# A change to a kernel

A Trainium2 kernel in raw Bass. Each change is traced through the code before it is run; then its result is given, and at the end why.

## The inputs

From the reference program:

~~~python
kernel_name = 'mk_gnn_preln_d2_gnn_r32_d9e01e'
~~~

The reference program's inputs, by name, type and shape:

~~~text
x: float32 [3125, 64]
src: int32 [103125]
dst: int32 [103125]
edge_attr_16: float32 [103125, 16]
edge_type_8: int32 [103125]
edge_weight1: float32 [103125, 1]
L0_gnn_weight: float32 [8, 64, 64]
L0_gnn_h_bias: float32 [64]
L0_gnn_loop_weight: float32 [64, 64]
L1_gnn_weights: float32 [5, 64, 128]
L1_gnn_biases: float32 [5, 64]
L1_gnn_edge_ws: float32 [5, 128, 16]
L1_gnn_edge_bs: float32 [5, 128]
L1_gnn_atts: float32 [5, 2, 128]
~~~

## The kernel

This version passes the check below. Parts that the changes do not touch are left out, as marked.

~~~python
from contextlib import ExitStack, contextmanager
import concourse.bass as bass
from concourse import mybir
ALU = mybir.AluOpType
ACT = mybir.ActivationFunctionType
AX = mybir.AxisListType.X
F32 = mybir.dt.float32
BF16 = mybir.dt.bfloat16
I32 = mybir.dt.int32
U16 = mybir.dt.uint16
P = 128
N, D = 3125, 64
NB = (N + P - 1) // P
NPAD = NB * P
# ... lines 15 to 17 left out
R = 8
EF = 16
LAYERS, HEADS = 5, 2
# ... lines 21 to 27 left out
G = 8
NG = 104
NT = NG * G
# ... lines 31 to 38 stand in the diff
NRB = NT // RB
W_PAY = EF + 4
ACC = 98
PER_BANK = 5
BANK = 512
NBANK = NB // PER_BANK
EA1 = EF + 1
XC = HEADS * D + 2 * HEADS
LB = 8
LH = LB // 2
# ... lines 49 to 55 left out
class Order:
    def __init__(self, eng, sem):
        self.eng, self.sem, self.base, self.n = eng, sem, 0, 0
    def step(self, ins):
        self.n += 1
        ins.then_inc(self.sem, 1)
    def settle(self):
        self.eng.wait_ge(self.sem, self.base + self.n)
    def link(self, ins):
        self.step(ins)
        self.settle()
    @contextmanager
    def loop(self, count, per):
        base, n = self.base, self.n
        with self.eng.Fori(0, count) as i:
            self.base, self.n = base + n + i * per, 0
            yield i
            assert self.n == per, (self.n, per)
        self.base, self.n = base, n + count * per
def build_gnn(nc, x, src, dst, edge_attr_16, edge_type_8, edge_weight1, L0_gnn_weight, L0_gnn_h_bias,
              L0_gnn_loop_weight, L1_gnn_weights, L1_gnn_biases, L1_gnn_edge_ws, L1_gnn_edge_bs, L1_gnn_atts, out):
    def dram(name, shape, dt=F32):
        return nc.dram_tensor(name, shape, dt, kind="Internal").ap()
# ... lines 79 to 88 left out
    tab1 = dram("tab1", [NPAD, HEADS * D])
    with ExitStack() as ctx:
        def sb(name, shape, dt=F32, where=ctx):
            return where.enter_context(nc.sbuf_tensor(name, shape, dt))
        def sem(name):
            return ctx.enter_context(nc.semaphore(name))
        ps = ctx.enter_context(nc.psum_tensor("ps", [P, 8, BANK], F32))
# ... lines 96 to 102 stand in the diff
        gate2 = sb("gate2", [P, 1])
        gate_act = sb("gate_act", [P, 2])
        x_res = sb("x_res", [P, NB, D])
# ... lines 106 to 112 stand in the diff
        var = sb("var", [P, NB])
        w_ext = sb("w_ext", [D, LAYERS, XC])
# ... lines 115 to 121 stand in the diff
            part_i = sb("part_i", [GE, 2, KE * TE], I32, prep)
            rows16 = sb("rows16", [GE, 2, KE * TE], U16, prep)
            edge_c = sb("edge_c", [TE, 6, GE, KE], F32, prep)
            lo_hot = sb("lo_hot", [TE, BUF3, KE, P], BF16, prep)
# ... lines 126 to 128 left out
            same = sb("same", [TE, BUF3, KE, TE], BF16, prep)
            payload = sb("payload", [TE, BUF3, KE * W_PAY], F32, prep)
            snap = sb("snap", [P, BUF3, KE + 1, NB], F32, prep)
            picked = sb("picked", [TE, KE, NB], F32, prep)
# ... lines 133 to 138 stand in the diff
            first = sb("first", [P, NB], F32, prep)
            has = sb("has", [P, NB], F32, prep)
            spare_row = sb("spare_row", [P, NB], F32, prep)
            before16 = sb("before16", [P, P], BF16, prep)
            ones16 = sb("ones16", [P, 1], BF16, prep)
            zeros16 = sb("zeros16", [P, BANK], BF16, prep)
# ... lines 145 to 160 stand in the diff
        head_run = sb("head_run", [NG, GS], BF16)
        head_neg = sb("head_neg", [NG, GS], BF16)
        tail_neg = sb("tail_neg", [NG, GS], BF16)
        row_flags = sb("row_flags", [P, 3, P])
        carry_row = sb("carry_row", [P, P])
        carry_col = sb("carry_col", [P, P])
# ... lines 167 to 176 stand in the diff
            edge_bias = sb("edge_bias", [P, LAYERS], F32, zero)
# ... lines 178 to 187 stand in the diff
                keep_back = sb("keep_back", [NG, GS], BF16, early)
                tail_run = sb("tail_run", [NG, GS], BF16, early)
                lo_i = sb("lo_i", [P, TC, P], I32, early)
# ... lines 191 to 219 stand in the diff
        pe_steps = sem("pe_steps")
        pool_steps = sem("pool_steps")
# ... lines 222 to 241 left out
        pos_ready = sem("pos_ready")
        back_in = [sem(f"back_in{q}") for q in range(2)]
# ... lines 244 to 250 stand in the diff
        hT_ready = sem("hT_ready")
        w0_in = sem("w0_in")
# ... lines 253 to 260 left out
        tab0_out = [sem(f"tab0_out{q}") for q in range(2)]
        tab0_staged = sem("tab0_staged")
# ... lines 263 to 273 left out
        ea_turned_ready = sem("ea_turned_ready")
        ce_done = sem("ce_done")
# ... lines 276 to 281 stand in the diff
        hots_out = [sem(f"hots_out{q}") for q in range(2)]
        hots_in = [sem(f"hots_in{q}") for q in range(LB // 2)]
# ... lines 284 to 292 left out
        tab1_out = sem("tab1_out")
# ... lines 294 to 296 left out
        s_src_ready = sem("s_src_ready")
# ... lines 298 to 308 left out
        stats_ready = sem("stats_ready")
        stats_out = sem("stats_out")
# ... lines 311 to 313 left out
        ea_in = [sem(f"ea_in{q}") for q in range(2)]
# ... lines 315 to 328 left out
        tab0_rows = tab0.rearrange("n (r d) -> (n r) d", d=D)
        tab0_blocks = tab0.rearrange("(b p) c -> b p c", p=P)
        ring_rows = ring[:].rearrange("p (t c) -> p t c", c=P)
# ... lines 332 to 337 left out
        def acc_all(c0, c1):
            return ps[:, 0:NBANK, 0:PER_BANK * ACC].rearrange("p k (b c) -> p k b c", c=ACC)[:, :, :, c0:c1]
        @block.gpsimd
        def _(pool):
# ... lines 342 to 354 left out
            nc.gpsimd.memset(x_res[:, NFULL, :], 0.0).then_inc(consts_ready, 1)
            pool.wait_ge(init_out, 48)
            def arrived(semaphore, value):
                pool.wait_ge(semaphore, value)
                order.settle()
                order.step(nc.gpsimd.tensor_tensor(gate[:], gate[:], gate[:], ALU.add))
            with order.loop(GE // BUF3, BUF3) as i:
                for q in range(BUF3):
                    arrived(pos_ready, i * BUF3 + q + 1)
                    for k in range(KE):
                        pool.indirect_dma_start(
                            slots, bass.IndirectOffsetOnAxis(ap=pos[:, q, k:k + 1], axis=0),
                            payload[:, q, k * W_PAY:(k + 1) * W_PAY], None).then_inc(scat[q], 16)
# ... lines 368 to 385 stand in the diff
                    pool.indirect_dma_start(
                        fill_dram, bass.IndirectOffsetOnAxis(ap=start_row[:, b:b + 1], axis=0),
# ... lines 388 to 400 stand in the diff
            sp.dma_start(edge_i[:, 1, :], src.rearrange("(g k) -> g k", g=GE)).then_inc(edges_in, 16)
            sp.dma_start(edge_i[:, 2, :], edge_type_8.rearrange("(g k) -> g k", g=GE)).then_inc(edges_in, 16)
# ... lines 403 to 405 left out
            sp.dma_start(x_res[:, 0:NFULL, :], nodes_in[0]).then_inc(x_in, 16)
            sp.dma_start(x_res[0:NREST, NFULL, :], nodes_in[1]).then_inc(x_in, 16)
            sp.wait_ge(empty_ready, 1)
            sp.dma_start(slots.rearrange("(p r c) w -> p r (c w)", p=P, c=4),
                         empty_slots[:].rearrange("p c w -> p (c w)").unsqueeze(1)
                         .to_broadcast([P, SL // (4 * P), 4 * W_PAY])).then_inc(init_out, 16)
            sp.dma_start(fill_dram[0:SL].rearrange("(p a r) c -> p a (r c)", p=P, r=FILL_ROWS),
                         empty_fill[:].rearrange("p r c -> p (r c)").unsqueeze(1)
                         .to_broadcast([P, SL // P // FILL_ROWS, FILL_ROWS * 4])).then_inc(init_out, 16)
# ... lines 415 to 450 left out
            with nc.allow_non_contiguous_dma(reason="small weights, turned"):
                sp.dma_start(edge_bias[:], L1_gnn_edge_bs.rearrange("l c -> c l")).then_inc(w1_in, 16)
                for h in range(HEADS):
# ... lines 454 to 459 left out
                    sp.dma_start(edge_w[h * EA1 + EF:(h + 1) * EA1, :, :],
                                 L1_gnn_edge_bs[:, h * D:(h + 1) * D].unsqueeze(0)).then_inc(w1_in, 16)
# ... lines 462 to 466 left out
            sp.dma_start(whole, lo16[:, 0:NT // P, :]).then_inc(keys_out, 16)
            sp.dma_start(left, lo16[0:NT % P, NT // P, :]).then_inc(keys_out, 16)
            with nc.allow_non_contiguous_dma(reason="the slots beside each row"):
                sp.dma_start(keys[1:NG, 0:1], keys[0:NG - 1, GS:GS + 1]).then_inc(keys_in, 16)
                sp.dma_start(keys[0:NG - 1, GS + 1:GS + 2], keys[1:NG, 1:2]).then_inc(keys_in, 16)
            def load_features(turns, i, j):
                sp.wait_ge(ea_used, turns * TURN + j + 1)
                sp.dma_start(ea_in_sb[:, j % 2, :],
                             ea_dram[:, bass.ds(i * (TURN * G * EF) + j * G * EF, G * EF)]).then_inc(ea_in[j % 2], 16)
# ... lines 476 to 479 left out
            with sp.Fori(0, NIT) as i:
                for j in range(TURN):
                    sp.wait_ge(hots_made, i * TURN + j + 1)
                    sp.dma_start(lo_in_sb[:, j % 2, :], lo_rows[bass.ds(i * TURN + j, 1)].rearrange("o s -> (o s)")
                                 .partition_broadcast(P)).then_inc(lo_in[j % 2], 16)
                    load_features(i, i, j)
            sp.wait_ge(hots_out[0], 16 + 32 * (NG // 2))
            sp.wait_ge(hots_out[1], 16 + 32 * (NG // 2))
# ... lines 488 to 493 stand in the diff
                                     lohot_dram[bass.ds(i * LB + 2 * q, 2)].rearrange("g p s -> p g s")
                                     ).then_inc(hots_in[q], 16)
                        sp.dma_start(hi_hot_n[:, pair, :],
                                     hihot_dram[bass.ds(i * LB + 2 * q, 2)].rearrange("g p s -> p g s")
# ... lines 498 to 502 left out
            sp.dma_start(out[0:NFULL * P].rearrange("(b p) d -> p b d", p=P), x_res[:, 0:NFULL, :]).then_inc(out_done, 16)
            sp.dma_start(out[NFULL * P:N], x_res[0:NREST, NFULL, :]).then_inc(out_done, 16)
            sp.wait_ge(out_done, 32)
        @block.tensor
        def _(pe):
# ... lines 508 to 556 left out
            def arrived(semaphore, value, b):
                pe.wait_ge(semaphore, value)
                nc.tensor.matmul(bank(b, P, 1), zeros[:, 0:P], zeros[:, 0:1], start=True, stop=True)
# ... lines 560 to 581 left out
            def zero_acc(waits):
                pe.wait_ge(acc_read, waits)
                for k in range(NBANK):
                    mm = nc.tensor.matmul(bank(k, P, PER_BANK * ACC), zeros[:, 0:P], zeros[:, 0:PER_BANK * ACC],
                                          start=True, stop=True)
# ... lines 587 to 600 stand in the diff
                        tile_off[0:1, bass.ds(i * (TURN * G) + j * G, G)], engines=[mybir.EngineType.PE],
                        min_val=0, max_val=(NBANK - 1) * BANK + (PER_BANK - 1) * ACC)
                    pe.wait_ge(sums_ready, turn * TURN + j + 1)
# ... lines 604 to 610 stand in the diff
            pe.wait_ge(tab0_staged, NB)
            for l in range(LAYERS):
# ... lines 613 to 630 left out
            pe.wait_ge(keys_ready, 1)
# ... lines 632 to 638 stand in the diff
                    if n >= 2:
                        arrived(hT_ready, (l + 1) * len(NODE_BATCHES) + n - 1, 5 + n % 2)
# ... lines 641 to 653 left out
                with pe.Fori(0, NG // LB) as i:
                    for q in range(LB):
                        if q % 2 == 0:
                            pe.wait_ge(hots_in[q // 2], l * (32 * (NG // LB)) + i * 32 + 32)
                        pe.wait_ge(sj_read, l * NG + i * LB + q + 1 + LH)
# ... lines 659 to 679 left out
                arrived(wcopied, l * HEADS + HEADS, 0)
                for k in range(NBANK):
# ... lines 682 to 688 stand in the diff
                    if n >= 8 and n % 4 == 0:
                        arrived(sumsT_ready, l * SB + n // 4 - 1, 5 + (n // 4) % 2)
                    mm = nc.tensor.transpose(bank(5 + (n // 4) % 2, HEADS * EA1, P, (n % 4) * P),
                                             sums[:, n, D:ACC], ident[:])
# ... lines 693 to 701 left out
        def _(dve):
# ... lines 703 to 720 left out
            for k in range(KE):
                dve.wait_ge(edge_turned, k + 1)
                last = V.tensor_copy(edge_c[:, :, :, k],
                                     bank(k % 2, TE, 6 * GE).rearrange("e (a g) -> e a g", a=6))
                last.then_inc(edge_turn_used, 1)
# ... lines 726 to 753 left out
            with order.loop(GE // BUF3, 3 * BUF3) as i:
                for q in range(BUF3):
# ... lines 756 to 765 left out
                    V.tensor_tensor(same[:, q, :, :], same[:, q, :, :],
                                    before16[0:TE, 0:TE].unsqueeze(1).to_broadcast([TE, KE, TE]),
                                    ALU.mult).then_inc(pos_masks, 1)
# ... lines 769 to 787 left out
            V.memset(att[:], 0.0).then_inc(w1_zeroed, 1)
# ... lines 789 to 802 stand in the diff
                    order.link(last)
            dve.wait_ge(x_in, 32)
            layernorm(x_res, h_sb, 1)
            for n, (b0, nb) in enumerate(NODE_BATCHES):
                dve.wait_ge(hT_turned, n + 1)
                V.tensor_copy(hT[:, b0 * P:(b0 + nb) * P], bank(5 + n % 2, D, nb * P)).then_inc(hT_ready, 1)
# ... lines 809 to 812 left out
            for b in range(NB):
                dve.wait_ge(proj_done, b + 1)
                if b >= 2:
                    dve.wait_ge(tab0_out[b % 2], 16 * (b // 2))
                V.tensor_tensor(tab0_sb[:, b % 2, :].rearrange("p (r d) -> p r d", d=D),
                                bank(5 + b % 2, P, R * D).rearrange("p (r d) -> p r d", d=D),
                                bias_types[:].unsqueeze(1).to_broadcast([P, R, D]), ALU.add).then_inc(tab0_staged, 1)
            V.memset(gate2[:], 0.0).then_inc(back_packed, 2)
            with dve.Fori(0, NRB // 2) as i:
                for q in range(2):
                    dve.wait_ge(back_in[q], i * 16 + 16)
                    rows = back[:, q, :].rearrange("e (t w) -> e t w", w=W_PAY)
                    V.tensor_copy(pay[:, :, bass.ds((i * 2 + q) * RB, RB)].rearrange("e a t -> e t a"), rows[:, :, EF:W_PAY])
                    V.tensor_copy(ea_pack[:, q, :].rearrange("e (t f) -> e t f", f=EF), rows[:, :, 0:EF]).then_inc(back_packed, 1)
            dve.wait_ge(back_packed, NRB + 2)
# ... lines 828 to 837 stand in the diff
                order.link(V.scalar_tensor_tensor(out=blk[:], in0=iota_tile[:], scalar=tile0[:, b:b + 1], in1=blk[:],
                                                  op0=ALU.is_ge, op1=ALU.add))
            order.step(V.scalar_tensor_tensor(out=rel[:], in0=blk[:], scalar=-float(P), in1=pay[:, 1, :],
                                              op0=ALU.mult, op1=ALU.add))
# ... lines 842 to 848 left out
            V.tensor_copy(tile_off[:], off_f[:, 1, :]).then_inc(tiles_ready, 1)
            dve.wait_ge(w1_turned, 1)
            V.tensor_copy(w_turned[:].rearrange("p l d -> p (l d)"), bank(5, P, LAYERS * D)).then_inc(w1_copied, 1)
# ... lines 852 to 854 left out
            V.tensor_copy(edge_att[:], bank(6, EF, LAYERS * HEADS, 32)).then_inc(edge_att_ready, 1)
# ... lines 856 to 878 left out
            for k, flags in enumerate((head_run[:, GS - 1:GS], tail_run[:, 0:1])):
                V.tensor_copy(carry_col[0:NG, 0:4], flags.to_broadcast([NG, 4])).then_inc(flags_cols, 1)
                dve.wait_ge(flags_turned, k + 1)
                order.link(V.tensor_copy(row_flags[0:4, 2 * k, :], bank(7, 4, P, k * P)))
            order.step(V.tensor_scalar(row_flags[0:4, 1, :], row_flags[0:4, 0, :], -1.0, BIG, ALU.add, ALU.mult))
            order.link(V.tensor_scalar(row_flags[0:4, 2, :], row_flags[0:4, 2, :], -1.0, BIG, ALU.add, ALU.mult))
# ... lines 885 to 920 stand in the diff
            def carry(columns, n, flags, backward, nothing, r, l):
# ... lines 922 to 946 left out
            with order.loop(LAYERS, PER_LAYER) as l:
                V.tensor_scalar(h_sb[:], h_sb[:], 0.0, None, ALU.max).then_inc(h_ready, 1)
                for n, (b0, nb) in enumerate(NODE_BATCHES):
                    dve.wait_ge(hT_turned, (l + 1) * len(NODE_BATCHES) + n + 1)
                    V.tensor_copy(hT_l[:, b0 * P:(b0 + nb) * P], bank(5 + n % 2, D, nb * P)).then_inc(hT_ready, 1)
                for n in range(XB):
                    nb = min(NB, n * 3 + 3) - n * 3
                    dve.wait_ge(xt_done, l * XB + n + 1)
                    V.tensor_copy(xt_sb[:, n * 3:n * 3 + nb, :].rearrange("p b c -> p (b c)"),
                                  bank(n % 4, P, nb * XC)).then_inc(xt_copied, 1)
# ... lines 957 to 961 left out
                V.scalar_tensor_tensor(out=node_terms[:, :, HEADS:], in0=loop_w[:, 0, :, :], scalar=NEG_SLOPE,
                                       in1=loop_w[:, 0, :, :], op0=ALU.mult, op1=ALU.max).then_inc(fill_ready, 1)
# ... lines 964 to 969 left out
                V.tensor_copy(s_src3[:, 2, :, :], s_src[:, 1, :, :]).then_inc(s_src_ready, 1)
                with order.loop(NG // LB, 4) as i:
                    for half in range(2):
                        for q in range(half * LH, half * LH + LH):
                            dve.wait_ge(sj_done, l * NG + i * LB + q + 1)
                            if q % 2 == 0:
                                dve.wait_ge(hots_in[q // 2], l * (32 * (NG // LB)) + i * 32 + 32)
                            V.tensor_tensor(
# ... lines 978 to 980 left out
                                .to_broadcast([P, G, HEADS, NB]), ALU.mult).then_inc(sj_read, 1)
                        dve.wait_ge(sj_read, l * NG + i * LB + half * LH + LH + LB)
                        order.link(V.tensor_reduce(sj_part[:].rearrange("p h t -> p t h"),
                                                   sj_picked.rearrange("p q u h b -> p (q u) h b"), AX, ALU.add))
                        t0 = i * (LB * G) + half * (LH * G)
# ... lines 986 to 1032 left out
                for h in range(HEADS):
                    order.link(V.tensor_scalar(running[:, h, :], total[:, h, :], 1e-16, None, ALU.add))
                    order.link(V.reciprocal(running[:, h, :], running[:, h, :]))
                    V.tensor_tensor(scores[:, h, :], scores[:, h, :], running[:, h, :],
                                    ALU.mult).then_inc(weights_ready, 1)
# ... lines 1038 to 1061 stand in the diff
                                        .to_broadcast([P, G, HEADS, EF]),
                                        w.unsqueeze(3).to_broadcast([P, G, HEADS, EF]), ALU.mult).then_inc(ea_used, 1)
                        V.tensor_copy(edge_sums[:, :, :, EF], w)
                        order.settle()
# ... lines 1066 to 1074 stand in the diff
                                ALU.subtract).then_inc(loop_shifted, 1)
                dve.wait_ge(loop_exp, l + 1)
# ... lines 1077 to 1081 left out
                for n, (b0, nb) in enumerate(NODE_BATCHES):
                    dve.wait_ge(sums_turned, l * SB + n + 1)
                    V.tensor_copy(sumsT[:, b0 * P:(b0 + nb) * P], bank(5 + n % 2, HEADS * EA1, nb * P)).then_inc(sumsT_ready, 1)
# ... lines 1085 to 1094 left out
            V.tensor_tensor(x_res[:], x_res[:], h_sb[:], ALU.add).then_inc(x_done, 1)
        @block.scalar
        def _(act):
# ... lines 1098 to 1107 left out
            nc.scalar.activation(var[:], var[:], ACT.Sqrt).then_inc(std_ready, 1)
            for b in range(NB):
                act.wait_ge(tab0_staged, b + 1)
                act.dma_start(tab0_blocks[b], tab0_sb[:, b % 2, :]).then_inc(tab0_out[b % 2], 16)
            with act.Fori(0, NIT) as i:
# ... lines 1113 to 1136 stand in the diff
                nc.scalar.activation(scores, scores, ACT.Exp)
                nc.scalar.activation(running, running, ACT.Exp).then_inc(exp_done, 1)
                arrived(dens_ready, l + 1)
                nc.scalar.copy(filled[0:NG, :, HEADS:].rearrange("g s h -> g h s"), total).then_inc(stats_ready, 1)
# ... lines 1141 to 1146 stand in the diff
_INS = ["x", "src", "dst", "edge_attr_16", "edge_type_8", "edge_weight1", "L0_gnn_weight", "L0_gnn_h_bias",
        "L0_gnn_loop_weight", "L1_gnn_weights", "L1_gnn_biases", "L1_gnn_edge_ws", "L1_gnn_edge_bs", "L1_gnn_atts"]
# ... lines 1149 to 1159 left out
    for i, (shape, dtype) in enumerate(_OUTS):
# ... lines 1161 to 1165 left out
~~~

## The check

Each version is built for the chip and then run in the instruction-level simulator with its race detector on. The run must end, and the outputs must be finite and agree with the reference within bounds. A version can fail by a data race, a semaphore race, a deadlock, NaN or inf, wrong values, a read of memory that it has not written, or a refusal by the build. The simulator fills memory that was never written with NaN and refuses most reads of bytes that still belong to an earlier tile.

## Change 1, to the kernel above

~~~diff
--- before.py
+++ after.py
@@ -31,8 +31,7 @@
 SL = NT * P
 GS = G * P
 assert NT >= (E + (P - 1) * NB) // P + 1
-RING = 13
-TURN = 2 * RING
+TURN = 26
 NIT = NG // TURN
 assert NIT * TURN == NG
 RB = NG // 2
@@ -96,7 +95,6 @@
         ident = sb("ident", [P, P])
         iota_row = sb("iota_row", [P, P])
         iota_col = sb("iota_col", [P, 1])
-        before = sb("before", [P, P])
         ones = sb("ones", [P, P])
         zeros = sb("zeros", [P, BANK])
         gate = sb("gate", [P, 1], I32)
@@ -106,7 +104,7 @@
         h_sb = sb("h_sb", [P, NB, D])
         start_row = sb("start_row", [P, NB], I32)
         rel = sb("rel", [P, NT])
-        idx = sb("idx", [P, NT + RING * G], I32)
+        idx = sb("idx", [P, NT + TURN * G], I32)
         tile_off = sb("tile_off", [1, NT], I32)
         tile0 = sb("tile0", [P, NB])
         mean = sb("mean", [P, NB])
@@ -115,7 +113,6 @@
         edge_w = sb("edge_w", [HEADS * EA1, LAYERS, D])
         bias_out = sb("bias_out", [P, LAYERS, D])
         att_bias = sb("att_bias", [P, LAYERS, HEADS])
-        src_hi = sb("src_hi", [P, NT])
         with ExitStack() as prep:
             edge_i = sb("edge_i", [GE, 3, KE * TE], I32, prep)
             edge_t = sb("edge_t", [GE, 6, KE, TE], F32, prep)
@@ -133,6 +130,7 @@
             base_at = sb("base_at", [TE, KE], F32, prep)
             pos = sb("pos", [TE, BUF3, KE], I32, prep)
             hist = sb("hist", [P, NB], F32, prep)
+            before = sb("before", [P, P], F32, prep)
             tiles_i = sb("tiles_i", [P, NB], I32, prep)
             tiles_f = sb("tiles_f", [P, NB], F32, prep)
             tiles_cum = sb("tiles_cum", [P, NB], F32, prep)
@@ -145,16 +143,23 @@
             empty_slots = sb("empty_slots", [P, 4, W_PAY], F32, prep)
             empty_fill = sb("empty_fill", [P, FILL_ROWS, 4], F32, prep)
             empty_stats = sb("empty_stats", [P, NB, 4], F32, prep)
-        idx_stage = sb("idx_stage", [P, RING * G], I32)
-        ring = sb("ring", [P, RING * G * P])
-        hT = ring[0:D, 0:NPAD]
-        tab0_sb = ring[:, NPAD:NPAD + 2 * R * D].rearrange("p (q c) -> p q c", q=2)
-        back = ring[:, NPAD + 2 * R * D:NPAD + 2 * R * D + 2 * RB * W_PAY].rearrange("p (q c) -> p q c", q=2)
-        onehot = sb("onehot", [P, 2, G, P])
+        idx_stage = sb("idx_stage", [P, TURN * G], I32)
+        ring = sb("ring", [P, TURN * G * P])
+        ring0 = ring[:, 0:TURN * G * D].rearrange("p (t c) -> p t c", c=D)
+        left_over = ring[:, TURN * G * D:]
+        hT = left_over[0:D, 0:NPAD]
+        tab0_sb = left_over[:, NPAD:NPAD + 2 * R * D].rearrange("p (q c) -> p q c", q=2)
+        back = left_over[:, NPAD + 2 * R * D:NPAD + 2 * R * D + 2 * RB * W_PAY].rearrange("p (q c) -> p q c", q=2)
+        rest = left_over[:, NPAD + 2 * R * D + 2 * RB * W_PAY:]
+        iota_tile, blk = rest[:, 0:NT], rest[:, NT:2 * NT]
+        off_f = rest[0:1, 2 * NT:4 * NT].rearrange("p (a t) -> p a t", a=2)
+        ce_size, onehot_size, sums_size = LAYERS * HEADS * NT, 2 * G * P, 2 * G * D
+        ce_sb = left_over[:, 0:ce_size].rearrange("p (c t) -> p c t", t=NT)
+        onehot0 = left_over[:, ce_size:ce_size + onehot_size].rearrange("p (q t c) -> p q t c", q=2, t=G)
+        sums0 = left_over[:, ce_size + onehot_size:ce_size + onehot_size + sums_size].rearrange(
+            "p (q t c) -> p q t c", q=2, t=G)
+        centred = left_over[:, ce_size + onehot_size + sums_size:][:, 0:NB * D].rearrange("p (b d) -> p b d", d=D)
         ea_in_sb = sb("ea_in_sb", [P, 2, G * EF])
-        lo_hot_n = sb("lo_hot_n", [P, LB, GS], BF16)
-        hi_hot_n = sb("hi_hot_n", [P, LB, G * NB], BF16)
-        sums_in = sb("sums_in", [P, 2, G, ACC])
         keep = sb("keep", [NG, GS], BF16)
         keep_neg = sb("keep_neg", [NG, GS], BF16)
         keep_back_neg = sb("keep_back_neg", [NG, GS], BF16)
@@ -167,10 +172,10 @@
         carry_in = sb("carry_in", [P, 4])
         with ExitStack() as zero:
             pay = sb("pay", [P, 4, NT], F32, zero)
-            idx0 = sb("idx0", [P, NT + RING * G], I32, zero)
+            idx0 = sb("idx0", [P, NT + TURN * G], I32, zero)
+            src_hi = sb("src_hi", [P, NT], F32, zero)
             w_loop = sb("w_loop", [D, D], F32, zero)
             bias_types = sb("bias_types", [P, D], F32, zero)
-            centred = sb("centred", [P, NB, D], F32, zero)
             w_turned = sb("w_turned", [P, LAYERS, D], F32, zero)
             att = sb("att", [P, LAYERS, 2 * HEADS], F32, zero)
             edge_nat = sb("edge_nat", [P, LAYERS, EF], F32, zero)
@@ -178,10 +183,7 @@
             edge_att = sb("edge_att", [EF, LAYERS * HEADS], F32, zero)
             edge_att8 = sb("edge_att8", [P, G, LAYERS * HEADS], F32, zero)
             with ExitStack() as early:
-                iota_tile = sb("iota_tile", [P, NT], F32, early)
-                blk = sb("blk", [P, NT], F32, early)
                 idx0_f = sb("idx0_f", [P, NT], F32, early)
-                off_f = sb("off_f", [1, 2, NT], F32, early)
                 ea_pack = sb("ea_pack", [P, 2, RB * EF], F32, early)
                 w_types = sb("w_types", [D, R * D], F32, early)
                 keys = sb("keys", [NG, GS + 2], F32, early)
@@ -191,29 +193,39 @@
                 hi_i = sb("hi_i", [P, NT], I32, early)
                 lo16 = sb("lo16", [P, TC, P], BF16, early)
             ea_turned = sb("ea_turned", [P, 2, P], F32, zero)
-            ce_sb = sb("ce_sb", [P, LAYERS * HEADS, NT], F32, zero)
             lo_in_sb = sb("lo_in_sb", [P, 2, GS], BF16, zero)
+            lo_hot0 = sb("lo_hot0", [P, 2, GS], BF16, zero)
+            hi_hot0 = sb("hi_hot0", [P, 2, G * NB], BF16, zero)
         with ExitStack() as zero:
-            scores_all = sb("scores_all", [P, HEADS, GS], F32, zero)
-            filled = sb("filled", [P, GS, 4], F32, zero)
-            run_total = sb("run_total", [P, 2, HEADS, GS], F32, zero)
-            xt_sb = sb("xt_sb", [P, NB, XC], F32, zero)
             node_terms = sb("node_terms", [P, NB, 4], F32, zero)
             node_stats = sb("node_stats", [P, NB, 4], F32, zero)
             loop_w = sb("loop_w", [P, 4, NB, HEADS], F32, zero)
-            s_src = sb("s_src", [P, 2, HEADS, NB], F32, zero)
             s_src3 = sb("s_src3", [P, 3, HEADS, NB], BF16, zero)
             sj_part = sb("sj_part", [P, HEADS, LH * G], F32, zero)
             slot_vals = sb("slot_vals", [P, HEADS, NT], F32, zero)
-            weighted = sb("weighted", [P, 2, G, HEADS, D], F32, zero)
-            sj_picked = weighted[:].rearrange("p q t h d -> p (q t h d)")[:, 0:LH * G * HEADS * NB].rearrange(
-                "p (q u h b) -> p q u h b", q=LH, u=G, h=HEADS)
-        sums = filled[:].rearrange("p s c -> p (s c)")[:, 0:NB * ACC].rearrange("p (b c) -> p b c", c=ACC)
-        scores = scores_all[0:NG]
-        tmp_nodes = scores_all[:].rearrange("p h s -> p (h s)")[:, 0:NB * D].rearrange("p (b d) -> p b d", d=D)
-        running, total = run_total[0:NG, 0], run_total[0:NG, 1]
-        run_flat = run_total[:].rearrange("p a h s -> p (a h s)")[:, 0:NPAD]
-        hT_l, sumsT = run_flat[0:D], run_flat[0:HEADS * EA1]
+            picked_n = sb("picked_n", [P, NB * D], F32, zero)
+            with ExitStack() as nodes:
+                xt_sb = sb("xt_sb", [P, NB, XC], F32, nodes)
+            filled = sb("filled", [P, GS, 4], F32, zero)
+            with ExitStack() as stage:
+                s_src = sb("s_src", [P, 2, HEADS, NB], F32, stage)
+                hT_l = sb("hT_l", [D, NPAD], F32, stage)
+            with ExitStack() as stage:
+                lo_hot_n = sb("lo_hot_n", [P, LB, GS], BF16, stage)
+                hi_hot_n = sb("hi_hot_n", [P, LB, G * NB], BF16, stage)
+            with ExitStack() as stage:
+                scores_all = sb("scores_all", [NG, HEADS, GS], F32, stage)
+                run_total = sb("run_total", [NG, 2, HEADS, GS], F32, stage)
+            with ExitStack() as stage:
+                onehot = sb("onehot", [P, 2, G, P], F32, stage)
+                weighted = sb("weighted", [P, 2, G, HEADS, D], F32, stage)
+                sums_in = sb("sums_in", [P, 2, G, ACC], F32, stage)
+            with ExitStack() as stage:
+                sums = sb("sums", [P, NB, ACC], F32, stage)
+                sumsT = sb("sumsT", [HEADS * EA1, NPAD], F32, stage)
+        sj_picked = picked_n[:].rearrange("p (q u h b) -> p q u h b", q=LH, u=G, h=HEADS)
+        tmp_nodes = picked_n[:].rearrange("p (b d) -> p b d", d=D)
+        scores, running, total = scores_all[:], run_total[:, 0], run_total[:, 1]
         consts_ready = sem("consts_ready")
         dve_steps = sem("dve_steps")
         act_steps = sem("act_steps")
@@ -244,7 +256,7 @@
         back_used = sem("back_used")
         ea_out = [sem(f"ea_out{q}") for q in range(2)]
         staged = sem("staged")
-        gathered = [sem(f"gathered{j}") for j in range(RING)]
+        gathered = [sem(f"gathered{j}") for j in range(TURN)]
         sums_ready = sem("sums_ready")
         sums_used = sem("sums_used")
         hT_turned = sem("hT_turned")
@@ -276,6 +288,7 @@
         ce_filled = sem("ce_filled")
         ce_out = sem("ce_out")
         ce_in = sem("ce_in")
+        xt_back = sem("xt_back")
         ea_used = sem("ea_used")
         lo_in = [sem(f"lo_in{q}") for q in range(2)]
         hots_made = sem("hots_made")
@@ -368,18 +381,18 @@
             pool.wait_ge(prep_over, 1)
             nc.gpsimd.iota(iota_tile[:], [[1, G], [G, NG]], base=0, channel_multiplier=0,
                            allow_small_or_imprecise_dtypes=True).then_inc(tiles_iota, 1)
-            def gather(table, width, it):
+            def gather(table, ring_rows, it):
                 for j in range(TURN):
                     arrived(staged, it * TURN + j + 1)
-                    for t in range(j % RING * G, (j % RING + 1) * G):
+                    for t in range(j * G, (j + 1) * G):
                         pool.indirect_dma_start(
-                            ring_rows[:, t, 0:width], None, table,
+                            ring_rows[:, t, :], None, table,
                             bass.IndirectOffsetOnAxis(ap=idx_stage[:, t:t + 1], axis=0),
-                        ).then_inc(gathered[j % RING], 16)
+                        ).then_inc(gathered[j], 16)
             pool.wait_ge(tab0_out[0], 16 * ((NB + 1) // 2))
             pool.wait_ge(tab0_out[1], 16 * (NB // 2))
             with order.loop(NIT, TURN) as i:
-                gather(tab0_rows, D, i)
+                gather(tab0_rows, ring0, i)
             with order.loop(LAYERS, 2 + NG + 1) as l:
                 arrived(fill_ready, l + 1)
                 for b in range(NB):
@@ -388,13 +401,13 @@
                         node_terms[:, b, :], None).then_inc(fill_out, 16)
                 arrived(tab1_out, l * 16 + 16)
                 with order.loop(NIT - 1, TURN) as i:
-                    gather(tab1, HEADS * D, (l + 1) * NIT + i)
+                    gather(tab1, ring_rows, (l + 1) * NIT + i)
                 arrived(stats_out, l * 16 + 16)
                 for b in range(NB):
                     pool.indirect_dma_start(
                         node_stats[:, b, :], None, stats_dram,
                         bass.IndirectOffsetOnAxis(ap=start_row[:, b:b + 1], axis=0)).then_inc(node_stats_in, 16)
-                gather(tab1, HEADS * D, (l + 1) * NIT + NIT - 1)
+                gather(tab1, ring_rows, (l + 1) * NIT + NIT - 1)
         @block.sync
         def _(sp):
             sp.dma_start(edge_i[:, 0, :], dst.rearrange("(g k) -> g k", g=GE)).then_inc(edges_in, 16)
@@ -488,6 +501,8 @@
             with sp.Fori(0, LAYERS) as l:
                 with sp.Fori(0, NG // LB) as i:
                     for q in range(LB // 2):
+                        if q == 0:
+                            sp.wait_ge(s_src_ready, l + 1)
                         sp.wait_ge(sj_read, l * NG + i * LB + 2 * q + 2)
                         pair = slice(2 * q, 2 * q + 2)
                         sp.dma_start(lo_hot_n[:, pair, :],
@@ -587,14 +602,15 @@
                 mm.then_inc(sums_used, 2)
             def edge_products(i, j):
                 q = j % 2
-                pe.wait_ge(ea_in[q], i * (16 * RING) + (j // 2 + 1) * 16)
+                pe.wait_ge(ea_in[q], i * (8 * TURN) + (j // 2 + 1) * 16)
                 nc.tensor.transpose(bank(5, P, P, q * P), ea_in_sb[:, q, :], ident[:]).then_inc(ea_back_turned, 1)
                 arrived(ea_turned_ready, i * TURN + j + 1, 6)
                 nc.tensor.matmul(bank(6, P, G * LAYERS * HEADS, q * P), ea_turned[:, q, :],
                                  edge_att8[:].rearrange("p k c -> p (k c)"), start=True, stop=True).then_inc(ce_done, 1)
-            def add_up(width, turn, i):
+            def add_up(onehot, sums_in, turn, i):
                 for j in range(TURN):
                     q = j % 2
+                    width = sums_in.shape[3]
                     if width == D:
                         edge_products(i, j)
                     _, offs = nc.values_load_multi_w_load_instructions(
@@ -604,7 +620,7 @@
                     for u in range(G):
                         mm = nc.tensor.matmul(
                             ps[:].rearrange("p k c -> p (k c)")[:, bass.ds(offs[u], width)],
-                            onehot[:, q, u, :], sums_in[:, q, u, 0:width],
+                            onehot[:, q, u, :], sums_in[:, q, u, :],
                             start=False, stop=True, skip_group_check=True)
                     mm.then_inc(sums_used, 1)
             pe.wait_ge(w1_in, 16 * (4 + 2 * HEADS + HEADS * (LAYERS + 1)))
@@ -632,7 +648,7 @@
             zero_acc(1)
             pe.wait_ge(tiles_ready, 1)
             with pe.Fori(0, NIT) as i:
-                add_up(D, i, i)
+                add_up(onehot0, sums0, i, i)
             with pe.Fori(0, LAYERS) as l:
                 arrived(h_ready, l + 2, 5)
                 for n, (b0, nb) in enumerate(NODE_BATCHES):
@@ -682,7 +698,7 @@
                     nc.tensor.matmul(bank(k, P, PER_BANK * ACC), zeros[:, 0:P], zeros[:, 0:PER_BANK * ACC],
                                      start=True, stop=True)
                 with pe.Fori(0, NIT) as i:
-                    add_up(ACC, (l + 1) * NIT + i, i)
+                    add_up(onehot[:], sums_in[:], (l + 1) * NIT + i, i)
                 for n in range(NB):
                     if n == 0:
                         arrived(sums_copied, l + 1, 5)
@@ -789,14 +805,14 @@
             def layernorm(x_sums, h_out, n):
                 order.link(V.tensor_reduce(mean[:], x_sums[:], AX, ALU.add))
                 order.link(V.tensor_scalar(mean[:], mean[:], -1.0 / D, None, ALU.mult))
-                order.link(V.tensor_tensor(centred[:], x_sums[:], mean[:].unsqueeze(2).to_broadcast([P, NB, D]), ALU.add))
-                order.link(V.tensor_tensor(h_out[:], centred[:], centred[:], ALU.mult))
+                order.link(V.tensor_tensor(centred, x_sums[:], mean[:].unsqueeze(2).to_broadcast([P, NB, D]), ALU.add))
+                order.link(V.tensor_tensor(h_out[:], centred, centred, ALU.mult))
                 order.link(V.tensor_reduce(var[:], h_out[:], AX, ALU.add))
                 V.tensor_scalar(var[:], var[:], 1.0 / D, LN_EPS, ALU.mult, ALU.add).then_inc(var_ready, 1)
                 dve.wait_ge(std_ready, n)
                 order.link(V.reciprocal(var[:], var[:]))
-                order.link(V.tensor_tensor(centred[:], centred[:], var[:].unsqueeze(2).to_broadcast([P, NB, D]), ALU.mult))
-                last = V.tensor_scalar(h_out[:], centred[:], 0.0, None, ALU.max)
+                order.link(V.tensor_tensor(centred, centred, var[:].unsqueeze(2).to_broadcast([P, NB, D]), ALU.mult))
+                last = V.tensor_scalar(h_out[:], centred, 0.0, None, ALU.max)
                 if n == 1:
                     last.then_inc(h_ready, 1)
                 else:
@@ -828,10 +844,10 @@
             order.step(V.scalar_tensor_tensor(out=idx0_f[:], in0=pay[:, 2, :], scalar=float(R), in1=pay[:, 3, :],
                                               op0=ALU.mult, op1=ALU.add))
             order.step(V.tensor_copy(idx[:, 0:NT], pay[:, 2, :]))
-            order.step(V.tensor_copy(idx[:, NT:], pay[:, 2, 0:RING * G]))
-            order.link(V.tensor_copy(idx0[:, NT:], pay[:, 2, 0:RING * G]))
+            order.step(V.tensor_copy(idx[:, NT:], pay[:, 2, 0:TURN * G]))
+            order.link(V.tensor_copy(idx0[:, NT:], pay[:, 2, 0:TURN * G]))
             order.link(V.tensor_copy(idx0[:, 0:NT], idx0_f[:]))
-            V.tensor_copy(idx_stage[:], idx0[:, 0:RING * G]).then_inc(staged, RING)
+            V.tensor_copy(idx_stage[:], idx0[:, 0:TURN * G]).then_inc(staged, TURN)
             dve.wait_ge(tiles_iota, 1)
             order.link(V.tensor_scalar(blk[:], iota_tile[:], tile0[:, 1:2], None, ALU.is_ge))
             for b in range(2, NB):
@@ -885,36 +901,38 @@
             for free, count in ((ea_used, 2), (hots_made, 2), (hots_out[0], 16), (hots_out[1], 16)):
                 V.memset(gate2[:], 0.0).then_inc(free, count)
                 dve.wait_ge(free, count)
+            for q in range(2):
+                dve.wait_ge(tab0_out[q], 16 * ((NB + 1 - q) // 2))
             with dve.Fori(0, NIT) as i:
                 for j in range(TURN):
                     q = j % 2
                     t0 = i * (TURN * G) + j * G
                     dve.wait_ge(ea_back_turned, i * TURN + j + 1)
                     V.tensor_copy(ea_turned[:, q, :], bank(5, P, P, q * P)).then_inc(ea_turned_ready, 1)
-                    dve.wait_ge(lo_in[q], i * (16 * RING) + (j // 2 + 1) * 16)
-                    dve.wait_ge(hots_out[q], i * (32 * RING) + (j // 2) * 32 + 16)
-                    V.tensor_scalar(lo_hot_n[:, q, :], lo_in_sb[:, q, :], iota_col[:, 0:1], None, ALU.is_equal)
-                    V.tensor_tensor(hi_hot_n[:, q, :].rearrange("p (u b) -> p u b", u=G),
+                    dve.wait_ge(lo_in[q], i * (8 * TURN) + (j // 2 + 1) * 16)
+                    dve.wait_ge(hots_out[q], i * (16 * TURN) + (j // 2) * 32 + 16)
+                    V.tensor_scalar(lo_hot0[:, q, :], lo_in_sb[:, q, :], iota_col[:, 0:1], None, ALU.is_equal)
+                    V.tensor_tensor(hi_hot0[:, q, :].rearrange("p (u b) -> p u b", u=G),
                                     iota_row[:, 0:NB].unsqueeze(1).to_broadcast([P, G, NB]),
                                     src_hi[:, bass.ds(t0, G)].unsqueeze(2).to_broadcast([P, G, NB]),
                                     ALU.is_equal).then_inc(hots_made, 1)
                     dve.wait_ge(sums_used, i * TURN + j + 1)
-                    V.tensor_tensor(onehot[:, q, :, :], iota_row[:].unsqueeze(1).to_broadcast([P, G, P]),
+                    V.tensor_tensor(onehot0[:, q, :, :], iota_row[:].unsqueeze(1).to_broadcast([P, G, P]),
                                     rel[:, bass.ds(t0, G)].unsqueeze(2).to_broadcast([P, G, P]), ALU.is_equal)
                     dve.wait_ge(ce_done, i * TURN + j + 1)
                     V.tensor_scalar(ce_sb[:, :, bass.ds(t0, G)],
                                     bank(6, P, G * LAYERS * HEADS, q * P).rearrange("p (u c) -> p c u", u=G),
                                     0.0, None, ALU.add).then_inc(ea_used, 1)
-                    r = j % RING * G
-                    dve.wait_ge(gathered[j % RING], i * (32 * G) + 16 * G * (j // RING + 1))
-                    V.tensor_tensor(sums_in[:, q, :, 0:D], ring_rows[:, r:r + G, 0:D],
+                    r = j * G
+                    dve.wait_ge(gathered[j], i * (16 * G) + 16 * G)
+                    V.tensor_tensor(sums0[:, q, :, :], ring0[:, r:r + G, :],
                                     pay[:, 0, bass.ds(t0, G)].unsqueeze(2).to_broadcast([P, G, D]),
                                     ALU.mult).then_inc(sums_ready, 1)
-                    V.tensor_copy(idx_stage[:, r:r + G], idx0[:, bass.ds(t0 + RING * G, G)]).then_inc(staged, 1)
+                    V.tensor_copy(idx_stage[:, r:r + G], idx0[:, bass.ds(t0 + TURN * G, G)]).then_inc(staged, 1)
             V.memset(gate2[:], 0.0).then_inc(ce_filled, 1)
             dve.wait_ge(sums_used, NG + 2)
-            order.link(V.tensor_copy(centred[:].rearrange("p (k b) d -> p k b d", b=PER_BANK), acc_all(0, D)))
-            order.link(V.tensor_tensor(x_res[:], x_res[:], centred[:], ALU.add))
+            order.link(V.tensor_copy(centred.rearrange("p (k b) d -> p k b d", b=PER_BANK), acc_all(0, D)))
+            order.link(V.tensor_tensor(x_res[:], x_res[:], centred, ALU.add))
             layernorm(x_res, h_sb, 2)
             dve.wait_ge(ce_out, 16)
             V.memset(gate2[:], 0.0).then_inc(sj_read, LB)
@@ -1038,24 +1056,25 @@
                 V.memset(gate2[:], 0.0).then_inc(dens_ready, 1)
                 for h in range(HEADS):
                     dve.wait_ge(wturned, l * HEADS + h + 1)
+                    dve.wait_ge(stats_ready, l + 1)
                     V.tensor_copy(slot_vals[:, h, :].rearrange("p (k c) -> p k c", k=2), ps[:, 2 * h:2 * h + 2, 0:NT // 2]
                                   ).then_inc(wcopied, 1)
                 with order.loop(NIT, TURN) as i:
                     for j in range(TURN):
                         q = j % 2
                         t0 = i * (TURN * G) + j * G
-                        r = j % RING * G
+                        r = j * G
                         w = slot_vals[:, :, bass.ds(t0, G)].rearrange("p h t -> p t h")
                         if j == 0:
                             dve.wait_ge(wcopied, l * HEADS + HEADS)
                         dve.wait_ge(sums_used, (l + 1) * NG + i * TURN + j + 1)
-                        dve.wait_ge(gathered[j % RING], l * (32 * G * NIT) + i * (32 * G) + 16 * G * (2 * NIT + j // RING + 1))
+                        dve.wait_ge(gathered[j], l * (16 * G * NIT) + i * (16 * G) + 16 * G * (NIT + 1))
                         order.step(V.tensor_tensor(
                             weighted[:, q], ring_rows[:, r:r + G, :].rearrange("p t (h d) -> p t h d", h=HEADS),
                             w.unsqueeze(3).to_broadcast([P, G, HEADS, D]), ALU.mult))
                         V.tensor_tensor(onehot[:, q, :, :], iota_row[:].unsqueeze(1).to_broadcast([P, G, P]),
                                         rel[:, bass.ds(t0, G)].unsqueeze(2).to_broadcast([P, G, P]), ALU.is_equal)
-                        dve.wait_ge(ea_in[q], (l + 1) * (16 * NG // 2) + i * (16 * RING) + 16 * (j // 2 + 1))
+                        dve.wait_ge(ea_in[q], (l + 1) * (16 * NG // 2) + i * (8 * TURN) + 16 * (j // 2 + 1))
                         edge_sums = sums_in[:, q, :, D:ACC].rearrange("p t (h f) -> p t h f", h=HEADS)
                         V.tensor_tensor(edge_sums[:, :, :, 0:EF],
                                         ea_in_sb[:, q, :].rearrange("p (t f) -> p t f", t=G).unsqueeze(2)
@@ -1066,9 +1085,10 @@
                         V.tensor_tensor(sums_in[:, q, :, 0:D], weighted[:, q, :, 0, :], weighted[:, q, :, 1, :],
                                         ALU.add).then_inc(sums_ready, 1)
                         V.tensor_copy(idx_stage[:, r:r + G],
-                                      idx[:, bass.ds(t0 + RING * G, G)]).then_inc(staged, 1)
+                                      idx[:, bass.ds(t0 + TURN * G, G)]).then_inc(staged, 1)
                 dve.wait_ge(sums_used, (l + 1) * NG + NG + 2)
-                order.link(V.tensor_copy(sums.rearrange("p (k b) c -> p k b c", b=PER_BANK), acc_all(0, ACC)))
+                order.link(V.tensor_copy(sums[:].rearrange("p (k b) c -> p k b c", b=PER_BANK), acc_all(0, ACC)))
+                dve.wait_ge(xt_back, l * 16 + 16)
                 dve.wait_ge(node_stats_in, l * (16 * NB) + 16 * NB)
                 order.link(V.tensor_tensor(loop_w[:, 0, :, :], node_stats[:, :, 0:HEADS], node_terms[:, :, HEADS:], ALU.max))
                 V.tensor_tensor(loop_w[:, 1, :, :], node_terms[:, :, HEADS:], loop_w[:, 0, :, :],
@@ -1113,24 +1133,26 @@
                 for j in range(TURN):
                     act.wait_ge(hots_made, i * TURN + j + 3)
                     act.dma_start(lohot_dram[bass.ds(i * TURN + j, 1)].rearrange("o p s -> (o p) s"),
-                                  lo_hot_n[:, j % 2, :]).then_inc(hots_out[j % 2], 16)
+                                  lo_hot0[:, j % 2, :]).then_inc(hots_out[j % 2], 16)
                     act.dma_start(hihot_dram[bass.ds(i * TURN + j, 1)].rearrange("o p s -> (o p) s"),
-                                  hi_hot_n[:, j % 2, :]).then_inc(hots_out[j % 2], 16)
+                                  hi_hot0[:, j % 2, :]).then_inc(hots_out[j % 2], 16)
             act.wait_ge(ce_filled, 1)
             act.dma_start(ce_dram.rearrange("l p c -> p l c"),
-                          ce_sb[:].rearrange("p (l h) t -> p l (h t)", h=HEADS)).then_inc(ce_out, 16)
+                          ce_sb.rearrange("p (l h) t -> p l (h t)", h=HEADS)).then_inc(ce_out, 16)
             act.wait_ge(var_ready, 2)
             nc.scalar.activation(var[:], var[:], ACT.Sqrt).then_inc(std_ready, 1)
             def arrived(semaphore, value):
                 act.wait_ge(semaphore, value)
                 order.settle()
                 order.step(nc.scalar.copy(gate_act[:, 1:2], gate_act[:, 0:1]))
-            with order.loop(LAYERS, 3) as l:
+            with order.loop(LAYERS, 4) as l:
                 act.wait_ge(xt_copied, l * XB + XB)
                 act.dma_start(tab1.rearrange("(b p) c -> p b c", p=P), xt_sb[:, :, 0:HEADS * D]).then_inc(tab1_out, 16)
                 act.dma_start(slot_vals[:].rearrange("p h t -> p (h t)"),
                               ce_dram[bass.ds(l, 1)].rearrange("o p c -> (o p) c")).then_inc(ce_in, 16)
                 act.wait_ge(fill_out, l * (16 * NB) + 16 * NB)
+                act.wait_ge(tab1_out, l * 16 + 16)
+                act.wait_ge(s_src_ready, l + 1)
                 act.dma_start(filled[0:NG].rearrange("g s c -> g (s c)"),
                               fill_dram[0:SL].rearrange("(g s) c -> g (s c)", g=NG)).then_inc(fill_in, 16)
                 arrived(shifted, l + 1)
@@ -1141,6 +1163,8 @@
                 act.wait_ge(stats_ready, l + 1)
                 act.dma_start(stats_dram[0:SL].rearrange("(g s) c -> g (s c)", g=NG),
                               filled[0:NG].rearrange("g s c -> g (s c)")).then_inc(stats_out, 16)
+                arrived(stats_out, l * 16 + 16)
+                act.dma_start(xt_sb[:, :, 0:HEADS * D], tab1.rearrange("(b p) c -> p b c", p=P)).then_inc(xt_back, 16)
                 arrived(loop_shifted, l + 1)
                 nc.scalar.activation(loop_w[:, 2, :, :], loop_w[:, 1, :, :], ACT.Exp).then_inc(loop_exp, 1)
 _OUTS = [((N, D), "float32")]
~~~

### Trace

1. The hunks in order.
 - Constants: RING goes and TURN = 26.
 - SBUF: `before` moves to prep and `src_hi` to the first zero scope. `idx` and `idx0` grow, and `ring` doubles.
 - `ring0`, `iota_tile`, `blk`, `off_f`, `ce_sb`, `onehot0`, `sums0` and `centred` become views of `ring`, and `hT`, `tab0_sb` and `back` move within it.
 - New `lo_hot0` and `hi_hot0` stand in the first zero scope. The second scope gets `xt_sb` under `filled`, and five stacked stages.
 - Semaphores: `gathered` has 26 entries, `xt_back` is new.
 - Pool: `gather` takes a ring view. SP: a wait on `s_src_ready`. PE: `add_up` takes its operands.
 - DVE: layernorm on the view, waits on `tab0_out`, `stats_ready` and `xt_back`, new counts.
 - ACT: hot buffers renamed, waits before the `filled` load, `xt_sb` reload, loop per 4.

2. Does it fit? NB = 25, NPAD = 3200, NT = 832, GS = 1024, XC = 132. Bytes per partition that persist:
 - consts and gates 3604;
 - x_res to var 24016;
 - w_ext to att_bias 5240;
 - idx_stage 832, ring 106496, ea_in_sb 1024;
 - six bf16 masks 12288;
 - row_flags to carry_in 2576.

 The sum is 156076. The second scope is 15212 up to picked_n, 16384 for filled, and the largest stage, scores_all plus run_total, 24576: 56172. The total is 212248 against about 208 KiB, the usable size the Trainium skill gives on its SBUF page. It fits with about 600 bytes, enough for small padding. The first scope peaks near 52.3 KB, below that.

3. Do the `ring` views collide? `left_over` has 208*64 = 13312 floats. hT 0-3200, tab0_sb to 4224, back to 6304, iota_tile to 7136, blk to 7968, off_f to 9632. Later ce_sb 0-8320, onehot0 to 10368, sums0 to 11392, centred to 12992, all in bounds. `ce_sb` overwrites `tab0_sb`, which ACT DMAs read; the new waits at 16*13 and 16*12 cover all 25 stores. `hT` readers on PE finish before `proj_done`. Pool writes `iota_tile` after `prep_over`. Layernorm 1 writes `centred` over former prep bytes; the prep lines that decide this are left out.

4. Do the counts hold? First trip: staged = 26 and gather j needs j+1. gathered[j] reaches 16*8 = 128 per trip, as i*128+128 waits. Middle trip i=2 waits 384. In layer 0, i=0 waits 128*5 = 640 after four trips of phase 0; the last trip of layer 4 waits 2048+384+640 = 3072 = 24*128. ea_in: 8*26 = 208 per trip is thirteen loads per buffer. Pool steps 2+104+1 match the three arrivals plus 104. ACT arrives on shifted, dens_ready, stats_out, loop_shifted: four. No circle appears: staged is 130 after phase 0, and node_stats needs only stats_out, which does not wait for the last gather.

5. Is `xt_sb` under `filled` safe? ACT loads `filled` after `fill_out`, `tab1_out` and `s_src_ready`. After `stats_out` it restores the columns 0:128 from `tab1`, and DVE waits `xt_back` before the node stage. The next layer's copies follow that wait. Closed.

6. Do the five stages follow each other safely? SP now waits `s_src_ready` before filling `lo_hot_n` over `s_src` and `hT_l`, and PE finished `hT_l` before `xt_done`. DVE waits every `sj_done` before scores. `onehot`, `weighted` and `sums_in` come after `wturned` and `stats_ready`, so PE and ACT have left scores and run_total. `sums` follows the full `sums_used`, and `sumsT` likewise. These transitions hold on the printed lines.

7. Who still reads the first scope when layer 0 starts? First-scope offsets: pay 13312, idx0 17472, src_hi 20800, w_loop to edge_att8 about 23372, then (early closed) ea_turned 24396, lo_in_sb 28492, lo_hot0 28492-32588, hi_hot0 32588-33388. Second scope: picked_n ends 15212, xt_sb 28412, filled 31596, s_src 31996, hT_l 31996-44796. So `hT_l`, on partitions 0-63, covers the end of lo_hot0 slot 1 and all of hi_hot0, and `s_src` lies on lo_hot0 slot 1. Padding by tens of bytes does not change that.

8. Is the last read of those bytes ordered before `V.tensor_copy(hT_l...)`? ACT reads by `act.dma_start(lohot_dram..., lo_hot0[:, j % 2, :]).then_inc(hots_out[j % 2], 16)` and the hihot DMA. DVE waits `i * (16 * TURN) + (j // 2) * 32 + 16`; its last wait, i=3, j=24 or 25, is 1248+384+16 = 1648. The full count is 16+32*52 = 1680. The last pair of DMAs on each q, 32 more, is never waited by a printed DVE line.

9. Does another chain carry it? SP waits 1680, but its next printed increment is `hots_in`, issued after `s_src_ready`, which follows the hT_l writes. `std_ready` comes from an ACT activation, which does not wait for DMAs. PE's `hT_turned` rests on `h_ready`, from DVE. DVE does wait `ce_out`, a later DMA on ACT's queue. The Trainium skill's DMA page says a semaphore write lands after earlier writes of that SDMA engine, yet also that completion is not FIFO per issuing engine, and gives the DMA's own completion semaphore as the ordering to use. `ce_out` therefore makes a bad overlap unlikely in time, but it is not the wait for these reads. Before the change the hot buffers persisted, and SP's 1680 wait guarded their next write.

10. Forecast: space, counts and stage reuse close. What remains is DVE writing `hT_l` in layer 0 over `hi_hot0` and `lo_hot0` while the final ACT stores may still read them, with no semaphore between. A race detector would most likely report that first. The counterweight is the `ce_out` wait on the same queue, if the detector counts it as ordering.

Verdict before the run: it fails with a data race (chance of passing: 38 in 100).

### Result

The version passed the check.

## Why change 1 passed

A near version failed with a data race:

~~~text
RaceCondition: Single-core race (core 0)
WRITE(ring) without proper synchronization with prior op READ(ring) that updates tab0_out0 to 208, but this WRITE only waited on tab0_out0 >= 192. The prior op is SDMA packets on HWDGE queue of Activation (qActDynamicHW) engines 0,1,2,3,4,5,6,7,8,9,10,11,12,13,14,15 (#24 on engine 0).
Prior Instruction I-14063 : ACT DMACopy wait:S[tab0_staged]>=25 out=[dt.float32@tab0_set+1572864:[[512, 128], [1, 512]]] in=[dt.float32@ring_set+16512:[[26624, 128], [1, 512]]] queue=qActDynamicHW mode=Copy oob_is_err=True cce_op=AluOpType.bypass single_packet=False ant_dge_precooked=True  update:S[tab0_out0]+=16
[cut]
~~~

From that version to this one:

~~~diff
--- before.py
+++ after.py
@@ -500,7 +500,8 @@
             sp.wait_ge(hots_out[1], 16 + 32 * (NG // 2))
             with sp.Fori(0, LAYERS) as l:
-                sp.wait_ge(s_src_ready, l + 1)
                 with sp.Fori(0, NG // LB) as i:
                     for q in range(LB // 2):
+                        if q == 0:
+                            sp.wait_ge(s_src_ready, l + 1)
                         sp.wait_ge(sj_read, l * NG + i * LB + 2 * q + 2)
                         pair = slice(2 * q, 2 * q + 2)
@@ -901,4 +902,6 @@
                 V.memset(gate2[:], 0.0).then_inc(free, count)
                 dve.wait_ge(free, count)
+            for q in range(2):
+                dve.wait_ge(tab0_out[q], 16 * ((NB + 1 - q) // 2))
             with dve.Fori(0, NIT) as i:
                 for j in range(TURN):
@@ -1143,5 +1146,5 @@
                 order.settle()
                 order.step(nc.scalar.copy(gate_act[:, 1:2], gate_act[:, 0:1]))
-            with order.loop(LAYERS, 3) as l:
+            with order.loop(LAYERS, 4) as l:
                 act.wait_ge(xt_copied, l * XB + XB)
                 act.dma_start(tab1.rearrange("(b p) c -> p b c", p=P), xt_sb[:, :, 0:HEADS * D]).then_inc(tab1_out, 16)
@@ -1161,5 +1164,5 @@
                 act.dma_start(stats_dram[0:SL].rearrange("(g s) c -> g (s c)", g=NG),
                               filled[0:NG].rearrange("g s c -> g (s c)")).then_inc(stats_out, 16)
-                act.wait_ge(stats_out, l * 16 + 16)
+                arrived(stats_out, l * 16 + 16)
                 act.dma_start(xt_sb[:, :, 0:HEADS * D], tab1.rearrange("(b p) c -> p b c", p=P)).then_inc(xt_back, 16)
                 arrived(loop_shifted, l + 1)
~~~

The place where it could most easily have broken is `ce_sb` laid over `tab0_sb` in `left_over`. `tab0_sb` slot 0 is floats 3200 to 3711 of `left_over`. In the first trip, row c = 4 of `ce_sb` starts at 3328, so DVE writes inside it.

ACT stores slot 0 for 13 of the 25 blocks, so `tab0_out[0]` ends at 208. DVE's staging loop waits only `16 * (b // 2)`, which is 192 at b = 24. The near version's message names exactly this: a store waiting on `tab0_staged` >= 25, reading at 16512 = 13312 + 3200, with 192 waited and 208 needed. The writer is not named; it is likely the first `ce_sb` write. Pool's own wait for 208 does not help there, because DVE waits on `gathered[j]` only after that write.

The added `dve.wait_ge(tab0_out[q], 16 * ((NB + 1 - q) // 2))` gives 208 and 192, before the loop. What decides is that only the full count of 208 shows the last store is over, and in the near version DVE waits for no later ACT store before that write: its first `hots_out` wait, for 16, is met by the memset. The other lines that differ do not touch this pair.

On a chip. No chip run of this version is shown, and a pass in the simulator leaves that open.

The trace in hindsight. Steps 9 and 10 went wrong; the counts in step 8 are right. Step 3 had already closed the real risk with the right counts. The overlap of `hT_l` with `lo_hot0` and `hi_hot0` is real, and DVE's last direct wait is 1648 of 1680. Step 9 then set `dve.wait_ge(ce_out, 16)` aside as "not the wait for these reads".

The hazard is a write after a read. The DMA skill page says that within one queue of one SDMA engine, a later descriptor's completion guarantees that earlier ones have finished reading. The hot stores and the later `ce_sb` store are all on ACT's queue, and each has 128 partitions as its slowest dimension, so each uses all 16 engines. `ce_out` at 16 therefore covers every engine. The "not FIFO" warning quoted in step 9 concerns a DMA on fewer engines following one on 16. The pass agrees, though it does not show which chain the detector credited. Step 10's "with no semaphore between", and the race it forecast from it, are therefore false.

To carry over. When a new view is laid over a double-buffered staging area, compare the writer's last wait with the final count of the stores, and with an odd block count do it per slot. Before calling a store's read unordered, check whether a later awaited DMA on the same queue and the same engines already covers that read.
